# A change to a kernel

A Trainium2 kernel in raw Bass. Each change is traced through the code before it is run; then its result is given, and at the end why.

## The kernel

This version passes the check below. Parts that the changes do not touch are left out, as marked.

~~~python
from contextlib import ExitStack
import concourse.bass as bass
from concourse import mybir
F32 = mybir.dt.float32
F32R = mybir.dt.float32r
I32 = mybir.dt.int32
ALU = mybir.AluOpType
ACT = mybir.ActivationFunctionType
AX = mybir.AxisListType.X
P = 128
def build(nc, a, out):
    D = a["L0_tok_wte"].shape[1]
    _, _, HD = a["p_wp"].shape
    _, HP, DT = a["p_vt"].shape
    HEADS = 2 * HP
    _, _, G = a["p_wpg"].shape
    G -= D
    _, _, NE = a["p_ln"].shape
    NP = a["p_phi"].shape[2] // NE
    NG, _, W1C, HID = a["p_w1"].shape
    NB, S, _ = out.shape
    NL = a["p_ints"].shape[1] - 2 * NB * S // P - NB
    DB = D - P
    Q = 64
    KT = S // P
    NT = NB * KT
    C = S // Q
    SLOTS = C + 1
    PC = P + 2 * DB + 2
    CB1, CB2 = P, P + DB
    XC = P + 2 * DB
    NX = NB * (KT + 1)
# ... lines 33 to 46 left out
    def sb(name, shape, dt=F32, where=None, side="left"):
        return (where or ctx).enter_context(nc.sbuf_tensor(name, shape, dt, side=side))
    def sem(name):
        return ctx.enter_context(nc.semaphore(name))
    with ctx:
# ... lines 52 to 85 left out
                names.append(sb(f"{tile}{b}", [P, S], F32R, where))
        attn0, front0, tops = ExitStack(), ExitStack(), ExitStack()
        keys(0, attn0)
        tok = sb("tok", [P, NX, D], where=front0)
        wpAh = sb("wpAh", [P, HD], F32R, front0)
        wpAl = sb("wpAl", [P, HD], F32R, front0)
        wpB1 = sb("wpB1", [P, HD], F32R, front0)
        wpB2 = sb("wpB2", [DB + 2, HD], F32R, front0)
        front0.close()
        queries(0, attn0)
        attn0.close()
        ec0 = sb("ec0", [P, KT, NS])
        top = sb("top", [P, NS], where=tops)
        ctop = sb("ctop", [P, NS], where=tops)
        tops.close()
        ct = sb("ct", [P, 2, KT, P])
        attn1, front1 = ExitStack(), ExitStack()
        keys(1, attn1)
        sq = sb("sq", [P, 2, HD], where=front1)
        qw = sb("qw", [P, 2, HD], where=front1)
        qm = sb("qm", [P, 2, HD], where=front1)
        wpT = sb("wpT", [P, 2, HD], where=front1)
        wvT = sb("wvT", [P, 2, HD], where=front1)
        woT = sb("woT", [P, HP, D], where=front1)
        front1.close()
        queries(1, attn1)
        attn1.close()
        ec1 = sb("ec1", [P, KT, NS])
        xs = sb("xs", [P, ST, 2 * P])
        values = ExitStack()
        pr = sb("pr", [P, NT, W2N], where=values)
        values.close()
        xsT = sb("xsT", [P, 2, NE, NB, NP])
        front, biases = ExitStack(), ExitStack()
        ints = sb("ints", [P, NX + NT + NL], I32, front)
        idsf = sb("idsf", [P, NT + NL], where=front)
        eq = sb("eq", [P, NT, NL], where=front)
        mask = sb("mask", [P, NT], where=front)
        msum = sb("msum", [P, 1], where=front)
        ones = sb("ones", [P, P], where=front)
        cnt = sb("cnt", [P, 4], where=front)
        xh = sb("xh", [P, 3, XC], where=front)
        xm = sb("xm", [P, NT, D + 1], where=front)
        nmean = sb("nmean", [P, NT], where=front)
        ss = sb("ss", [P, NT, HEADS], where=front)
        fac = sb("fac", [P, NT, HEADS], where=front)
        wT = sb("wT", [P, 3, 2, PC], where=front)
        wTq, wTk, wTv = (wT[:, y] for y in range(3))
        wpg = sb("wpg", [P, 2, D + G], where=front)
# ... lines 135 to 140 stand in the diff
        bs = sb("bs", [P, 2, HD], where=front)
        cc = sb("cc", [P, 2, D], where=front)
        cols = sb("cols", [P, 9 + NT + D], where=front)
        gamA, gamB, gamR = (cols[:, c:c + 1] for c in range(3))
        betA, betB = cols[:, 3:5], cols[0:DB, 5:7]
        valid, bproj = cols[:, 9:9 + NT], cols[:, 9 + NT:9 + NT + D]
        XH = sb("XH", [P, 2, NB * SLOTS * Q], F32R, front)
        XL = sb("XL", [P, 2, NB * SLOTS * Q], F32R, front)
        x1t = sb("x1t", [P, 3, XC], where=front)
        nAh = sb("nAh", [P, D], F32R, front)
        nAl = sb("nAl", [P, D], F32R, front)
        nB1 = sb("nB1", [P, D], F32R, front)
        nB2 = sb("nB2", [DB + 2, D], F32R, front)
        front.close()
        RING = 4
        W1N, W2C = W1C * HID, GE * HC * D
        XN = 1 + P + 2 * DB
        late, params = ExitStack(), ExitStack()
        zz = sb("zz", [P, 2, S], where=late)
        scs = sb("scs", [P, S], where=late)
        et = sb("et", [P, KT, P], where=late)
        uP = sb("uP", [P, NB, D], F32R, late)
        gw = sb("gw", [P, NT, P], where=params)
        phsq = gw[:].rearrange("p i c -> p (i c)").rearrange("p (h n) -> p h n", h=2)
        phT = sb("phT", [P, 2, NS], where=params)
        params.close()
        lsr = sb("lsr", [P, KT, NS], where=late)
        ph = sb("ph", [P, 3, NS], F32R, late)
        phAh, phAl, phB = ph[:, 0, :], ph[:, 1, :], ph[:, 2, :]
        x2a = sb("x2a", [P, KT, XN], where=late)
        X2H = sb("X2H", [P, 2, 2, P], F32R, late)
        X2L = sb("X2L", [P, 2, 2, P], F32R, late)
        self_ = sb("self_", [P, NE], where=biases)
        bdup = sb("bdup", [P, HID + D], where=biases)
        gm = sb("gm", [P, NT], where=biases)
        gs = sb("gs", [P, NT], where=biases)
        pss = sb("pss", [P, 2, NP], where=biases)
        prs = sb("prs", [P, 2, NP], where=biases)
        KV = XC + W2N
        sb("beyond", [P, W1N + W2C - NE - HID - D - 2 * NT - 4 * NP - 4 * KV], where=biases)
        kv = [sb(f"kv{part}", [rows, KV], F32R, biases) for part, rows in (("Ah", P), ("Al", P), ("B1", P), ("B2", DB + 2))]
        kAh, kAl, kB1, kB2 = (t[:, 0:XC] for t in kv)
        vAh, vAl, vB1, vB2 = (t[:, XC:KV] for t in kv)
        biases.close()
        late.close()
        second, experts = ExitStack(), ExitStack()
        x2b = sb("x2b", [P, KT, XN], where=second)
        second.close()
        AREA = 2 * S + S + KT * P + NB * D + KT * NS + 3 * NS + KT * XN + 8 * P
# ... lines 190 to 206 left out
        def bank(k, n=1):
            return ps[:, k:k + n, :].rearrange("p k c -> p (k c)")
        names = """in_ids in_tok in_wp in_attn in_mix in_phi barrier v_chain a_chain p_chain x1l_zeroed
              ones_ready half_ready mask_ready cnt_filled cnt_ready front_stats front_rstd xh_ready xT_filled xh_copied xl_ready
# ... lines 211 to 221 left out
        GR = NX // 2
# ... lines 223 to 245 left out
        ON_DVE = [(b, k) for b in range(NB) for k in range(KT) if (b, k) not in ON_POOL]
        def logit_bank(i):
            return 2 * (i % 2) if i < KT else 0
        def x2T_bank(i):
            return 4 + i % 2 if i < KT else 2 + i % 2
        def acc_bank(b, j):
            return bank(j if b else 4 + j)
        def slot_sums(b, j):
            return acc_bank(b, j).rearrange("p (t c) -> p t c", c=256)
        def ec(i):
            return (ec1 if i >= KT else ec0)[:, i % KT, :]
        def ls(b, k):
            return lsr[:, k % 4 if b else k, :]
        def ls_free(eng, b, k):
            if b:
                eng.wait_ge(m["dispatched"], k + 1)
        def shifted(eng, b, k):
            if (b, k) in ON_POOL:
                eng.wait_ge(m["d_shifted"], ON_POOL.index((b, k)) + 1)
            else:
                eng.wait_ge(m["d_shifted_v"], ON_DVE.index((b, k)) + 1)
        def half_of(blk):
            b, hf = divmod(blk, S // 512)
            return b, slice(hf * 512, (hf + 1) * 512)
        def x2(i):
            return x2a[:, i, :] if i < KT else x2b[:, i - KT, :]
        def pass_tiles(s):
            if FIRST_PASS <= s < FIRST_PASS + KT // PER_PASS:
                return [PER_PASS * (s - FIRST_PASS) + k for k in range(PER_PASS)]
            return []
        SETUP = ["beta", "kA", "kB1", "kB2", "nB2", "nB1", "nA", "vA", "vB1", "vB2"]
        SETUP_BANK = [7, 7, 6, 7, 6, 4, 5, 5, 6, 5]
        at = {n: k for k, n in enumerate(SETUP)}
        PARTS = {"A": (0, P), "B1": (CB1, P), "B2": (CB2, DB + 2)}
        def setup_bank(name):
            return bank(SETUP_BANK[at[name]])
        def tok_of(i):
            return (i // KT) * (KT + 1) + i % KT
        def q_bank(i):
            return bank((2, 3, 6)[i % 3])
        def h_bank(i):
            return bank((0, 1, 2, 7)[i % 4])
        def store_half(eng, jj):
            o4 = out.rearrange("b (q k j) d -> b q j k d", k=KT, j=2)
            for i in range(0, NT, 4):
                b, k = divmod(i, KT)
                eng.wait_ge(m["yp_taken"], NT * (ST - 1) + i + 4)
                eng.dma_start(o4[b, :, jj, k:k + 4, :], res[jj * Q:(jj + 1) * Q, i:i + 4, :]).then_inc(m["stored"], 16)
        @block.sync
# ... lines 295 to 307 stand in the diff
            sp.dma_start(lnT[:], a["p_ln"]).then_inc(m["in_phi"], 16)
            sp.wait_ge(m["pr_filled"], NT)
            sp.dma_start(self_[:], a["c_sel"]).then_inc(m["in_phi"], 16)
            sp.dma_start(bdup[:], a["p_bias"]).then_inc(m["in_phi"], 16)
            def load_w1(g):
                r = g % RING
                sp.dma_start(w1r[r], a["p_w1"][g]).then_inc(w1_loaded[r], 16)
            def load_w2(g):
                r = g % RING
                sp.dma_start(w2r[r], a["p_w2"][g]).then_inc(w2_loaded[r], 16)
            sp.wait_ge(m["bias_ready"], 1)
            load_w1(0)
            load_w2(0)
            sp.wait_ge(m["pair_done"], PAIRS)
            for g in (1, 2):
                load_w1(g)
                load_w2(g)
            meet(sp, 1)
            load_w1(3)
            load_w2(3)
            for g in range(NG - RING):
                sp.wait_ge(m["hid_filled"], g + 1)
                load_w1(g + RING)
                sp.wait_ge(m["y_ready"], g + 1)
                load_w2(g + RING)
            store_half(sp, 0)
            sp.wait_ge(m["stored"], 16 * 2 * NT // 4)
        @block.gpsimd
        def _(pool):
            pc = [0]
            def link(ins):
                pc[0] += 1
                ins.then_inc(m["p_chain"], 1)
                pool.wait_ge(m["p_chain"], pc[0])
            nc.gpsimd.memset(mhalf[:], -0.5)
            nc.gpsimd.memset(ones[:], 1.0).then_inc(m["ones_ready"], 1)
            pool.wait_ge(m["ones_ready"], 1)
            pool.wait_ge(m["in_ids"], 16)
            def gather(g):
                if g >= GR:
                    rows_in(pool, g - GR)
                nc.gpsimd.indirect_dma_start(
                    tok[:, g, :], None, a["L0_tok_wte"], bass.IndirectOffsetOnAxis(ap=ints[:, g:g + 1], axis=0)
                ).then_inc(gathered[g % GR], 16)
            def front_factors(lo, hi):
                t = slice(lo, hi)
                pool.wait_ge(m["front_stats"], hi)
                link(nc.gpsimd.tensor_tensor(rstd[:, t], ve[:, t], mhalf[:, 0:hi - lo], ALU.pow))
                nc.gpsimd.tensor_tensor(nmr[:, t], nmean[:, t], rstd[:, t], ALU.mult).then_inc(m["front_rstd"], hi - lo)
            def masked(i):
                pool.wait_ge(m["xh_ready"], i + 1)
                nc.gpsimd.tensor_scalar(xm[:, i, 0:D], xh[:, i % 3, 0:D], mask[:, i:i + 1], None, ALU.mult
                                        ).then_inc(m["xm_ready"], 1)
            for g in range(3):
# ... lines 362 to 378 stand in the diff
            def rsqrt(i, eps):
                link(nc.gpsimd.tensor_scalar(ve[:, i:i + 1], mv[:, i, 1:2], eps, None, ALU.add))
                return nc.gpsimd.tensor_tensor(rstd[:, i:i + 1], ve[:, i:i + 1], mhalf[:, 0:1], ALU.pow)
            def ln_factors(i, eps, done):
                link(rsqrt(i, eps))
                nc.gpsimd.tensor_scalar(nmr[:, i:i + 1], mv[:, i, 0:1], rstd[:, i:i + 1], -1.0,
                                        ALU.mult, ALU.mult).then_inc(done, 1)
            for i in range(NT):
                pool.wait_ge(m["h_stats"], i + 1)
                ln_factors(i, 1e-5, m["h_rstd"])
            nc.gpsimd.memset(gw[:], 0.0).then_inc(m["half_ready"], 1)
            pool.wait_ge(m["half_ready"], 1)
            for b in range(NB):
                pool.wait_ge(m["qp_filled"], QPS * (b + 1))
                nc.gpsimd.memset(X1L[b][DB:P, 1, :].bitcast(F32), 0.0).then_inc(m["x1l_zeroed"], 1)
            pool.wait_ge(m["x1l_zeroed"], NB)
            link(nc.gpsimd.memset(x2a[:, :, 0:1], 1.0))
            nc.gpsimd.memset(X2L[DB:P, :, 1, :].bitcast(F32), 0.0).then_inc(m["ones_written"], 1)
            pool.wait_ge(m["ones_written"], 1)
            pool.wait_ge(m["ph_summed"], 1)
            link(nc.gpsimd.tensor_scalar(prs[:], pss[:], 1e-6, None, ALU.add))
            nc.gpsimd.tensor_tensor(prs[:].rearrange("p c k -> p (c k)"), prs[:].rearrange("p c k -> p (c k)"),
                                    mhalf[:, 0:2 * NP], ALU.pow).then_inc(m["ph_rsqrt"], 1)
            def x2_factors(i):
                pool.wait_ge(m["f_stats"], i + 1)
                ln_factors(i, 1e-5, m["f_rstd"])
            def all_tokens_top():
                pool.wait_ge(m["top_ready"], KT - 1)
                nc.gpsimd.partition_all_reduce(ctop[:], top[:], P, bass.bass_isa.ReduceOp.max).then_inc(m["ctop_ready"], 1)
                pool.wait_ge(m["ctop_ready"], 1)
            def xs_factors(b, j):
                t = slice(2 * j, 2 * j + 2)
                pool.wait_ge(m["xs_stats"], PAIRS * b + j + 1)
                link(nc.gpsimd.tensor_tensor(xve[:, b, t], xve[:, b, t], mhalf[:, 0:2], ALU.pow))
                nc.gpsimd.tensor_tensor(xnb[:, b, t], xnb[:, b, t], xve[:, b, t], ALU.mult).then_inc(m["xs_rstd"], 1)
            def shift(b, k):
                pool.wait_ge(m["ctop_ready"], b + 1)
                ls_free(pool, b, k)
                nc.gpsimd.tensor_tensor(ls(b, k), ec(b * KT + k), ctop[:], ALU.subtract).then_inc(m["d_shifted"], 1)
            for s in range(1, NT + 1):
                x2_factors(s - 1)
                if s == FIRST_PASS + KT // PER_PASS - 1:
                    all_tokens_top()
                if s >= FIRST_PASS + KT // PER_PASS + 1:
                    for k in range(2):
                        n = 2 * (s - FIRST_PASS - KT // PER_PASS - 1) + k
                        if n < 4:
                            shift(*ON_POOL[n])
            pool.wait_ge(m["et_filled"], 2 * NT)
            nc.gpsimd.memset(x2b[:, :, 0:1], 1.0).then_inc(m["ones_written"], 1)
            for j in range(PAIRS):
                xs_factors(0, j)
            for x in ON_POOL[4:]:
                shift(*x)
            for j in range(PAIRS):
                xs_factors(1, j)
            meet(pool, 1)
            def choose(g):
                if g >= PB:
                    pool.wait_ge(m["y_filled"], g - PB + 1)
                nc.gpsimd.tensor_copy(pick[:, g % PB, :].rearrange("p (e r) -> p e r", e=GE),
                                      sel[:, GE * g:GE * (g + 1)].bitcast(F32).unsqueeze(2).broadcast_to([P, GE, NB * NP])
                                      ).then_inc(m["pick_ready"], 1)
            for g in range(PB):
                choose(g)
            for g in range(NG):
                t = g // 2
                if g + PB < NG:
                    choose(g + PB)
                pool.wait_ge(ys_stored[g % YB], 16 * (g // YB + 1))
                if t >= YR and g % 2 == 0:
                    pool.wait_ge(m["yp_filled"], NT * (t - YR + 1))
                rows = slice((g % 2) * GE * NP, (g % 2 + 1) * GE * NP)
                y4 = ys_dram[g].rearrange("(j b s) d -> b j s d", b=NB, s=NP)
                for b in range(NB):
                    nc.gpsimd.dma_start(ys[rows, t % YR, b, :], y4[b]).then_inc(ys_loaded[t % YR], 16)
        @block.tensor
        def _(pe):
            mm = nc.tensor.matmul
            def filled(ins):
                ins.then_inc(m["setup_filled"], 1)
            def product(dst, xH, xL, wAh, wAl, wB1, wB2):
                mm(dst, xH(0, P), wAh, start=True, stop=False)
                mm(dst, xH(0, P), wAl, start=False, stop=False)
                mm(dst, xL(0, P), wAh, start=False, stop=False)
                mm(dst, xH(1, P), wB1, start=False, stop=False)
                return mm(dst, xL(1, DB + 2), wB2, start=False, stop=True)
            def fill(name, free):
                if free:
                    pe.wait_ge(m["setup_taken"], free)
                return setup_bank(name)
            def prepare(name, free):
                lo, n = PARTS[name[1:]]
                pe.wait_ge(m["in_attn"], 16 * 2)
                d = fill(name, free)
                if name[0] == "k":
                    mm(d[0:n, 0:XC + 1], wTq[:, 0, lo:lo + n], wTk[:, 0, 0:XC + 1], start=True, stop=False)
                    last = mm(d[0:n, 0:XC + 1], wTq[0:DB, 1, lo:lo + n], wTk[0:DB, 1, 0:XC + 1], start=False, stop=True)
                else:
# ... lines 478 to 489 stand in the diff
                pe.wait_ge(m["xl_ready"], NT)
                d = bank(half)
                mm(d[0:n, :], cc[:, 0, lo:lo + n], wpT[:, 0, :], start=True, stop=False)
                mm(d[0:n, :], cc[0:DB + 1, 1, lo:lo + n], wpT[0:DB + 1, 1, :], start=False, stop=True
                   ).then_inc(m["bp_filled"], 1)
            pe.wait_ge(m["in_tok"], 16 * 2)
            pe.wait_ge(m["in_wp"], 16)
            d = setup_bank("beta")
            mm(d[DB:DB + 2, :], betA, wpT[:, 0, :], start=True, stop=False)
            last = mm(d[DB:DB + 2, :], betB, wpT[0:DB, 1, :], start=False, stop=True)
# ... lines 500 to 506 stand in the diff
            gram = bank(4)[:, 0:HP * DT].rearrange("p (t c) -> p t c", t=HP)
            cpr = bank(5)
            def tok_T(i):
                pe.wait_ge(m["xh_ready"], i + 1)
                if i >= 2:
                    pe.wait_ge(m["xl_ready"], i - 1)
                d = bank(i % 2)
                nc.tensor.transpose(d[:, 0:P], xh[:, i % 3, 0:P], ident[:])
                nc.tensor.transpose(d[:, P:2 * P], xh[:, i % 3, P:P + 2 * DB], ident[:]).then_inc(m["xT_filled"], 1)
            def cprime(i):
                nxt = tok_of(i) + 1
                pe.wait_ge(m["xm_ready"], i + 1)
                rows_in(pe, nxt)
                mm(cpr[:, 0:D], xm[:, i, 0:P], tok[:, nxt, :], start=(i == 0), stop=False, skip_group_check=True)
                mm(cpr[0:DB + 1, 256:256 + D], xm[:, i, P:D + 1], tok[:, nxt, :], start=False, stop=False,
                   skip_group_check=True).then_inc(m["cprime_done"], 1)
            def q_proj(i):
                b, k = divmod(i, KT)
                pe.wait_ge(m["xl_ready"], i + 1)
                if i >= 3:
                    pe.wait_ge(m["qw_ready"], i - 2)
                else:
                    pe.wait_ge(m["beta_ready"], 1)
                if i == 1:
                    pe.wait_ge(m["cnt_ready"], 1)
                c = slots(b, 2 * k + 1)
                product(q_bank(i), lambda h, n: XH[0:n, h, c], lambda h, n: XL[0:n, h, c],
                        wpAh[:], wpAl[:], wpB1[:], wpB2[:]).then_inc(m["q_filled"], 1)
            def grams(i):
                pe.wait_ge(m["qw_ready"], i + 1)
                for h in range(HEADS):
                    t, r = divmod(h, 2)
                    c = slice(h * DT, (h + 1) * DT)
                    last = mm(gram[r * DT:(r + 1) * DT, t, :], qw[:, i % 2, c], qm[:, i % 2, c], start=(i == 0 and t == 0),
                              stop=False, skip_group_check=True)
                last.then_inc(m["gram_done"], 1)
            pe.wait_ge(m["xl_ones"], 1)
            for s in range(1, NT + 5):
                if 3 <= s < NT + 3:
                    q_proj(s - 3)
                if s < NT + 1:
                    tok_T(s - 1)
                if 2 <= s < NT + 2:
                    cprime(s - 2)
                if s == NT + 3:
                    weigh(1)
                if 5 <= s:
                    grams(s - 5)
                if s == NT + 2:
                    weigh(0)
            prepare("kA", 1)
            pe.wait_ge(m["in_mix"], 16 * 5)
            pe.wait_ge(m["bs_ready"], 2)
            for t in range(HP):
                c = slice(t * P, (t + 1) * P)
                mm(bank(5)[:, c], wvT[:, 0, c], bs[:, 0, c], start=True, stop=False)
                last = mm(bank(5)[:, c], wvT[0:DB, 1, c], bs[0:DB, 1, c], start=False, stop=True)
            last.then_inc(m["update_done"], 1)
            pe.wait_ge(m["r1_ready"], 1)
            for r in range(2):
                rows = slice(r * DT, (r + 1) * DT)
                for t in range(HP):
                    last = mm(bank(r)[rows, t * DT:(t + 1) * DT], vt[rows, t, :], r1[rows, t, :], start=True, stop=True)
            last.then_inc(m["traces_done"], 1)
            prepare("kB1", 0)
            pe.wait_ge(m["tt_ready"], 1)
            for odd in range(2):
                for t in range(odd, HP, 2):
                    lo = t // 2 * 256
                    for r in range(2):
                        rows = slice(r * DT, (r + 1) * DT)
# ... lines 578 to 584 stand in the diff
            for name, free in (("nB2", at["kB1"] + 1), ("nB1", 0), ("nA", 0)):
                lo, n = PARTS[name[1:]]
                d = fill(name, free)
                for t in range(HP):
                    last = mm(d[0:n, 0:D], wpn[:, t, lo:lo + n], mm_[:, t, :], start=(t == 0), stop=(t == HP - 1))
                filled(last)
            pe.wait_ge(m["setup_taken"], at["nA"] + 1)
            pe.wait_ge(m["wn_ready"], NB)
            def mixed(i):
                b, k = divmod(i, KT)
                if i >= 4:
                    pe.wait_ge(m["x1_ready"], i - 3)
                    pe.wait_ge(m["h_taken"], i - 3)
                c = slots(b, 2 * k)
                product(h_bank(i)[:, 0:D], lambda h, n: XH[0:n, h, c], lambda h, n: XL[0:n, h, c],
                        nAh[:], nAl[:], nB1[:], nB2[:]).then_inc(m["h_filled"], 1)
            def x1_T(i):
                pe.wait_ge(m["x1_ready"], i + 1)
                if i >= 2:
                    pe.wait_ge(m["x1l_ready"], i - 1)
                d = bank(3 + i % 2)
                nc.tensor.transpose(d[:, 0:P], x1t[:, i % 3, 0:P], ident[:])
                nc.tensor.transpose(d[:, P:2 * P], x1t[:, i % 3, P:P + 2 * DB], ident[:]).then_inc(m["x1T_filled"], 1)
            def value_proj(i):
                pe.wait_ge(m["x1l_ready"], i + 1)
                if i == 0:
                    pe.wait_ge(m["setup_taken"], len(SETUP))
                if i >= 2:
                    pe.wait_ge(m["pr_taken"], i - 1)
                b, k = divmod(i, KT)
                c = slice(k * P, (k + 1) * P)
                product(bank(5 + i % 2)[:, 0:W2N], lambda h, n: X1H[b][0:n, h, c], lambda h, n: X1L[b][0:n, h, c],
                        vAh, vAl, vB1, vB2).then_inc(m["pr_filled"], 1)
            pe.wait_ge(m["xl_ones"], 1 + NB)
            for s in range(NT + 5):
                if s < NT:
                    mixed(s)
                if s == 0:
                    prepare("vA", 0)
                if s == 1:
                    prepare("vB1", 0)
                if 3 <= s < NT + 3:
                    x1_T(s - 3)
                if s == 3:
                    prepare("vB2", at["vA"] + 1)
                if 5 <= s:
                    value_proj(s - 5)
            def query(j):
                blk, c0 = divmod(j, 2)
                w = slice(P, XC) if c0 else slice(0, P)
# ... lines 635 to 644 left out
                mm(d, kB2[:, w], X1L[b][0:DB + 2, 1, n], start=False, stop=True).then_inc(m["qp_filled"], 1)
# ... lines 646 to 666 left out
            def scores(i, held):
                b, k = divmod(i, KT)
                n = slice(k * P, (k + 1) * P)
# ... lines 670 to 677 left out
                for hf in range(2):
                    d = bank(hf)
                    c = slice(hf * 512, (hf + 1) * 512)
# ... lines 681 to 690 left out
                for hf in range(2):
                    d = bank(2 + hf)
                    c = slice(hf * 512, (hf + 1) * 512)
# ... lines 694 to 711 left out
            def attend(i):
                b, k = divmod(i, KT)
                n = slice(k * P, (k + 1) * P)
# ... lines 715 to 735 left out
            def logits(i):
# ... lines 737 to 744 left out
                for hf in range(2):
                    d = bank(logit_bank(i) + hf)
                    c = slice(hf * 512, (hf + 1) * 512)
# ... lines 748 to 918 left out
        def _(act):
# ... lines 920 to 950 left out
            def round_up(name, scale, Ah, B1, B2, n):
                act.wait_ge(m["setup_filled"], at[name] + 1)
                d = setup_bank(name)
# ... lines 954 to 961 left out
            def round_k(name):
                Ah, _, B1, B2 = (t[:, 0:XC + 1] for t in kv)
                round_up(name, (SCALE, SCALE, SCALE), Ah, B1, B2, XC + 1)
            def round_v(name):
                Ah, _, B1, B2 = (t[:, XC + 1:KV] for t in kv)
# ... lines 967 to 972 left out
            sc.activation(aw[:, 3:4], ones[:, 0:1], ACT.Copy, scale=ones[:, 1:2])
            act.wait_ge(m["in_tok"], 16 * 2)
            act.wait_ge(m["in_wp"], 16)
            sc.activation(wpAh[:], wpT[:, 0, :], ACT.Copy, scale=gamA).then_inc(m["wp_hi"], 1)
            sc.activation(wpB1[:], wpT[:, 1, :], ACT.Copy, scale=gamB).then_inc(m["wp_hi"], 1)
            sc.activation(wpB2[0:DB, :], wpT[0:DB, 1, :], ACT.Copy, scale=gamB[0:DB])
            act.wait_ge(m["setup_filled"], 1)
            sc.copy(wpB2[DB:DB + 2, :], setup_bank("beta")[DB:DB + 2, :]).then_inc(m["setup_hi"], 1)
            act.wait_ge(m["mask_ready"], 1)
# ... lines 982 to 995 left out
            for r in range(2):
                rows = slice(r * DT, (r + 1) * DT)
                last = sc.copy(tt[rows, :, :], bank(5)[rows, :].rearrange("p (t c) -> p t c", t=HP)[:, :, r * DT:(r + 1) * DT])
# ... lines 999 to 1001 left out
            last = sc.copy(mm_[:, 0:HP:2, :], bank(2).rearrange("p (t c) -> p t c", t=2)[:, :, 0:D])
            last.then_inc(m["mm_ready"], 1)
            round_k("kB2")
            for name in SETUP[4:7]:
                round_n(name)
            sc.activation(aw[:, 1:2], ones[:, 0:1], ACT.Gelu)
# ... lines 1008 to 1182 left out
                sc.activation(hs[:, g % 2, :], bank(0)[:, 0:HID], ACT.Gelu).then_inc(m["hid_gelu"], 1)
            def c_turn(u):
                act.wait_ge(m["cT_filled"], u + 1)
                if u >= 2:
                    act.wait_ge(m["yp_filled"], KT * (u - 1))
                sc.copy(ct[:, u % 2].rearrange("p k c -> p (k c)"), bank(3, 2)).then_inc(m["cT_copied"], 1)
            gelus(0)
            for s in range(NG + LAG):
                if s + 1 < NG:
                    gelus(s + 1)
                if LAG - 1 <= s < NG + LAG - 1:
                    c_turn(s - LAG + 1)
                if s < NG:
                    act.wait_ge(m["y_ready"], s + 1)
                    sc.dma_start(ys_dram[s], ysb[:, s % YB, :]).then_inc(ys_stored[s % YB], 16)
            store_half(act, 1)
        @block.vector
        def _(dve):
            v = nc.vector
            vc = [0]
            def link(ins):
                vc[0] += 1
                ins.then_inc(m["v_chain"], 1)
                dve.wait_ge(m["v_chain"], vc[0])
            def bc(ap, shape):
                return ap.broadcast_to(shape)
            def f(ap):
                return ap.bitcast(F32)
            v.memset(f(XL[DB:P, 1, :]), 1.0).then_inc(m["xl_ones"], 1)
            dve.wait_ge(m["in_ids"], 16)
            link(v.tensor_copy(idsf[:], ints[:, NX:NX + NT + NL]))
            link(v.tensor_tensor(eq[:], bc(idsf[:, 0:NT].unsqueeze(2), [P, NT, NL]),
                                 bc(idsf[:, NT:NT + NL].unsqueeze(1), [P, NT, NL]), ALU.is_equal))
            link(v.tensor_reduce(mask[:], eq[:], AX, ALU.max))
            dve.wait_ge(m["in_tok"], 16 * 2)
            link(v.tensor_tensor(mask[:], mask[:], valid, ALU.mult))
            v.tensor_reduce(msum[:], mask[:], AX, ALU.add).then_inc(m["mask_ready"], 1)
            def remainder(out_, d, scale, hi):
                return v.scalar_tensor_tensor(out_, d, scale, f(hi), ALU.mult, ALU.subtract)
            def round_off(name, scale, Ah, Al, B1, B2, n):
                dve.wait_ge(m["setup_hi"], at[name] + 1)
                d = setup_bank(name)
                part = name[1:]
                if part == "A":
                    last = remainder(Al, d[:, 0:n], scale[0], Ah)
                elif part == "B1":
                    last = remainder(B1[DB:P, :], d[DB:P, 0:n], scale[1], B1[DB:P, :])
                else:
# ... lines 1231 to 1237 stand in the diff
            def round_v(name):
                round_off(name, [1.0] * 4, *(t[:, XC + 1:KV] for t in kv), D + G)
            def round_n(name):
                round_off(name, (gamA, gamB[DB:P], gamR[DB:DB + 2], gamR[DB:DB + 1]), nAh[:], nAl[:], nB1[:], nB2[:], D)
            def stats(i):
                rows_in(dve, tok_of(i))
                link(v.bn_stats(st6[:, i, :], tok[:, tok_of(i), :]))
                link(v.bn_aggr(mv[:, i, :], st6[:, i, :]))
                v.tensor_scalar(nmean[:, i:i + 1], mv[:, i, 0:1], -1.0, None, ALU.mult)
                v.tensor_scalar(ve[:, i:i + 1], mv[:, i, 1:2], 1e-5, None, ALU.add).then_inc(m["front_stats"], 1)
            stats(0)
            dve.wait_ge(m["wp_hi"], 1)
            remainder(wpAl[:], wpT[:, 0, :], gamA, wpAh[:])
            dve.wait_ge(m["wp_hi"], 2)
            link(remainder(wpB1[DB:P, :], wpT[DB:P, 1, :], gamB[DB:P], wpB1[DB:P, :]))
            stats(1)
            dve.wait_ge(m["setup_hi"], 1)
            beta_row = setup_bank("beta")[DB:DB + 2, :]
            link(v.tensor_tensor(wpB2[DB:DB + 2, :], beta_row, f(wpB2[DB:DB + 2, :]), ALU.subtract))
# ... lines 1257 to 1262 stand in the diff
            v.tensor_scalar(cnt[:, 3:4], cnt[:, 1:2], TRACE_LR, None, ALU.mult).then_inc(m["cnt_ready"], 1)
            def lo_parts(i):
                b, k = divmod(i, KT)
                lo = (b * SLOTS + 2 * k + 1) * Q
                dve.wait_ge(m["xh_copied"], i + 1)
                d = bank(i % 2)
                v.tensor_tensor(XL[:, 0, lo:lo + P], d[:, 0:P], f(XH[:, 0, lo:lo + P]), ALU.subtract)
                ins = v.tensor_tensor(XL[0:DB, 1, lo:lo + P], d[0:DB, P:2 * P], f(XH[0:DB, 1, lo:lo + P]), ALU.subtract)
                ins.then_inc(m["xl_ready"], 1)
            def wrap(b):
                dve.wait_ge(m["xl_ready"], (b + 1) * KT)
                z, e = b * SLOTS * Q, (b * SLOTS + SLOTS - 1) * Q
                v.tensor_copy(XH[:, :, z + 1:z + Q], f(XH[:, :, e:e + Q - 1]))
                v.tensor_copy(XL[:, :, z + 1:z + Q], f(XL[:, :, e:e + Q - 1]))
                v.memset(f(XH[:, :, z:z + 1]), 0.0)
                v.memset(f(XL[:, :, z:z + 1]), 0.0).then_inc(m["wn_ready"], 1)
            def norms(i):
                dve.wait_ge(m["q_squared"], i + 1)
                v.tensor_reduce(ss[:, i, :], sq[:, i % 2, :].rearrange("p (h c) -> p h c", h=HEADS), AX,
                                ALU.add).then_inc(m["q_normed"], 1)
                dve.wait_ge(m["q_normed"], i + 1)
                link(v.tensor_scalar(ss[:, i, :], ss[:, i, :], 1e-16, None, ALU.max))
                link(v.reciprocal(fac[:, i, :], ss[:, i, :]))
            def erase_q(i):
                dve.wait_ge(m["qm_ready"], i + 1)
                if i >= 2:
                    dve.wait_ge(m["gram_done"], i - 1)
# ... lines 1290 to 1295 stand in the diff
                if 2 <= s < NT + 2:
                    lo_parts(s - 2)
                if s == NT + 2:
                    dve.wait_ge(m["cprime_done"], NT)
                    v.tensor_scalar(cc[:, 0, :], bank(5)[:, 0:D], gamA, cnt[:, 3:4], ALU.mult, ALU.mult)
                    v.tensor_scalar(cc[0:DB + 1, 1, :], bank(5)[0:DB + 1, 256:256 + D], gamR[0:DB + 1], cnt[0:DB + 1, 3:4],
                                    ALU.mult, ALU.mult).then_inc(m["cc_ready"], 1)
# ... lines 1303 to 1313 stand in the diff
                        v.tensor_scalar(eyeP[rows, :], ident[rows, rows], TRACE_DECAY, None, ALU.mult)
            dve.wait_ge(m["gram_done"], NT)
            v.scalar_tensor_tensor(r1[:], bank(4)[:, 0:HP * DT].rearrange("p (t c) -> p t c", t=HP), cnt[:, 2:3],
                                   bc(eyeP[:].unsqueeze(1), [P, HP, DT]), ALU.mult, ALU.add).then_inc(m["r1_ready"], 1)
            wrap(1)
            round_k("kA")
            def traces(k):
                return bank(k)[:, 0:HP * DT].rearrange("p (t c) -> p t c", t=HP)
            dve.wait_ge(m["update_taken"], 1)
            dve.wait_ge(m["traces_done"], 1)
            v.tensor_tensor(tt[0:DT], traces(0)[0:DT], tt[0:DT], ALU.add)
            v.tensor_tensor(tt[DT:P], traces(1)[DT:P], tt[DT:P], ALU.add).then_inc(m["tt_ready"], 1)
            round_k("kB1")
            dve.wait_ge(m["mix_done"], 2)
            v.tensor_copy(mm_[:, 1:HP:2, :], bank(3).rearrange("p (t c) -> p t c", t=2)[:, :, 0:D]).then_inc(m["mm_ready"], 1)
            round_k("kB2")
            for name in SETUP[4:7]:
                round_n(name)
            def logits_of(b):
                t = slice(b * KT, (b + 1) * KT)
                return t, pr[:, t, 1 + D:W2N]
            def shift_groups(b):
                t, logit = logits_of(b)
                dve.wait_ge(m["g_gelu"], b + 1)
                link(v.tensor_reduce(gm[:, t], logit, AX, ALU.max))
                v.tensor_tensor(logit, logit, bc(gm[:, t].unsqueeze(2), [P, KT, G]), ALU.subtract).then_inc(m["g_shifted"], 1)
            def norm_groups(b):
                t, logit = logits_of(b)
                dve.wait_ge(m["g_exp"], b + 1)
                link(v.tensor_reduce(gs[:, t], logit, AX, ALU.add))
                link(v.reciprocal(gs[:, t], gs[:, t]))
                dve.wait_ge(m["half_ready"], 1)
                v.tensor_tensor(gw[:, t, 0:G], logit, bc(gs[:, t].unsqueeze(2), [P, KT, G]), ALU.mult)
                v.tensor_tensor(gw[:, t, DB:DB + G], logit, bc(gs[:, t].unsqueeze(2), [P, KT, G]), ALU.mult
                                ).then_inc(m["gw_ready"], 1)
            dve.wait_ge(m["xl_ones"], 1 + NB)
            for s in range(NT + 4):
                if s in (1, 2, 4):
                    round_v({1: "vA", 2: "vB1", 4: "vB2"}[s])
                if s == KT + 7:
                    shift_groups(0)
                if s >= 4:
                    i = s - 4
                    b, k = divmod(i, KT)
                    c = slice(k * P, (k + 1) * P)
                    dve.wait_ge(m["x1h_ready"], i + 1)
                    d = bank(3 + i % 2)
                    v.tensor_tensor(X1L[b][:, 0, c], d[:, 0:P], f(X1H[b][:, 0, c]), ALU.subtract)
                    v.tensor_tensor(X1L[b][0:DB, 1, c], d[0:DB, P:2 * P], f(X1H[b][0:DB, 1, c]), ALU.subtract
# ... lines 1363 to 1519 left out
            def xs_stats(b, j):
                t = slice(2 * j, 2 * j + 2)
# ... lines 1522 to 1534 left out
            def xsT_tiles(b, j):
                dve.wait_ge(m["xsT_filled"], PAIRS * b + j + 1)
                e = slice(2 * EPT * j, 2 * EPT * (j + 1))
# ... lines 1538 to 1632 left out
def front_packs(x, links, gamma, beta, w_proj, w_val, w_out, traces, w_qkv, b_qkv, w_aproj, b_aproj, w_gp, phi):
# ... lines 1634 to 1658 left out
    packs = {"p_ints": np.concatenate([ids, mids, rows], axis=1), "p_cols": np.concatenate(cols, axis=1),
             "p_wp": chunks(w_proj.T, 2), "p_wpn": by_pair(widened(w_proj)), "p_wv": chunks(w_val.T),
             "p_wo": by_pair(w_out.T), "p_vt": by_pair(traces.reshape(hd, -1)), "p_qkv": np.stack(qkv, axis=1),
             "p_wpg": chunks(np.concatenate([w_aproj, w_gp], axis=1)),
# ... lines 1663 to 1684 left out
~~~

## The check

Each version is built for the chip and then run in the instruction-level simulator with its race detector on. The run must end, and the outputs must be finite and agree with the reference within bounds. A version can fail by a data race, a semaphore race, a deadlock, NaN or inf, wrong values, a read of memory that it has not written, or a refusal by the build. The simulator fills memory that was never written with NaN and refuses most reads of bytes that still belong to an earlier tile.

## Change 1, to the kernel above

~~~diff
--- before.py
+++ after.py
@@ -135,6 +135,7 @@
         wpn = sb("wpn", [P, HP, PC], where=front)
         vt = sb("vt", [P, HP, DT], where=front)
         eyeP = sb("eyeP", [P, DT], where=front)
+        bpair = sb("bpair", [P, 2 * HP], where=front)
         r1 = sb("r1", [P, HP, DT], where=front)
         tt = sb("tt", [P, HP, DT], where=front)
         mm_ = sb("mm", [P, HP, D], where=front)
@@ -295,13 +296,16 @@
         def _(sp):
             sp.dma_start(ints[:], a["p_ints"]).then_inc(m["in_ids"], 16)
             sp.dma_start(wpT[:], a["p_wp"]).then_inc(m["in_wp"], 16)
-            sp.wait_ge(m["front_stats"], 2)
+            sp.wait_ge(m["front_stats"], 6)
             sp.dma_start(wT[:], a["p_qkv"]).then_inc(m["in_attn"], 16)
-            sp.dma_start(wpg[:], a["p_wpg"]).then_inc(m["in_attn"], 16)
+            sp.wait_ge(m["front_stats"], 8)
             sp.dma_start(wvT[:], a["p_wv"]).then_inc(m["in_mix"], 16)
             sp.dma_start(vt[:], a["p_vt"]).then_inc(m["in_mix"], 16)
+            sp.wait_ge(m["front_stats"], 10)
+            sp.dma_start(wpn[:], a["p_wpn"]).then_inc(m["in_mix"], 16)
+            sp.wait_ge(m["front_stats"], 12)
             sp.dma_start(woT[:], a["p_wo"]).then_inc(m["in_mix"], 16)
-            sp.dma_start(wpn[:], a["p_wpn"]).then_inc(m["in_mix"], 16)
+            sp.dma_start(wpg[:], a["p_wpg"]).then_inc(m["in_attn"], 16)
             sp.dma_start(aw[:, 0:1], a["L0_attn_alpha"].broadcast_to([P, 1])).then_inc(m["in_mix"], 16)
             sp.wait_ge(m["h_filled"], 1)
             sp.dma_start(phT[:], a["p_phi"]).then_inc(m["in_phi"], 16)
@@ -362,17 +366,18 @@
                 gather(g)
             front_factors(0, 1)
             gather(3)
+            gather(4)
             front_factors(1, 3)
-            gather(4)
+            pool.wait_ge(m["mask_ready"], 1)
+            masked(0)
             gather(5)
             gather(6)
-            pool.wait_ge(m["mask_ready"], 1)
-            for i in range(NT):
-                if i + 7 < NX:
-                    gather(i + 7)
-                if i % 2 == 0 and i + 3 < NT:
-                    front_factors(i + 3, min(i + 5, NT))
+            for i in range(1, NT):
+                if i + 6 < NX:
+                    gather(i + 6)
                 masked(i)
+                if i % 2 and i + 2 < NT:
+                    front_factors(i + 2, min(i + 4, NT))
             pool.wait_ge(m["xm_ready"], NT)
             for b in range(NB):
                 nc.gpsimd.memset(X1L[b][DB:P, 1, :].bitcast(F32), 1.0).then_inc(m["xl_ones"], 1)
@@ -478,12 +483,6 @@
                     mm(d[0:n, 0:D + G], wTv[:, 0, lo:lo + n], wpg[:, 0, :], start=True, stop=False)
                     last = mm(d[0:n, 0:D + G], wTv[0:DB, 1, lo:lo + n], wpg[0:DB, 1, :], start=False, stop=True)
                 filled(last)
-            def beta_of_pairs():
-                d = setup_bank("kB2")[:, 400:400 + 2 * HP]
-                for t in range(HP):
-                    c = slice(t * P, (t + 1) * P)
-                    mm(d[:, 2 * t:2 * t + 2], wpT[:, 0, c], betA, start=True, stop=False)
-                    mm(d[:, 2 * t:2 * t + 2], wpT[0:DB, 1, c], betB, start=False, stop=True)
             def weigh(half):
                 lo, n = ((0, P), (P, DB))[half]
                 pe.wait_ge(m["cc_ready"], 1)
@@ -500,7 +499,12 @@
             filled(last)
             pe.wait_ge(m["mask_ready"], 1)
             pe.wait_ge(m["ones_ready"], 1)
-            mm(bank(3)[:, 0:1], ones[:], msum[:], start=True, stop=True).then_inc(m["cnt_filled"], 1)
+            mm(bank(3)[:, 0:1], ones[:], msum[:], start=True, stop=True)
+            for t in range(HP):
+                c, o = slice(t * P, (t + 1) * P), slice(2 + 2 * t, 4 + 2 * t)
+                mm(bank(3)[:, o], wpT[:, 0, c], betA, start=True, stop=False)
+                last = mm(bank(3)[:, o], wpT[0:DB, 1, c], betB, start=False, stop=True)
+            last.then_inc(m["cnt_filled"], 1)
             def slots(b, s):
                 lo = (b * SLOTS + s) * Q
                 return slice(lo, lo + P)
@@ -578,7 +582,6 @@
                         last = mm(bank(2 + odd)[rows, lo:lo + D], tt[rows, t, :], woT[rows, t, :], start=True, stop=True)
                 last.then_inc(m["mix_done"], 1)
             pe.wait_ge(m["setup_taken"], at["kA"] + 1)
-            beta_of_pairs()
             prepare("kB2", at["kA"] + 1)
             pe.wait_ge(m["mm_ready"], 2)
             pe.wait_ge(m["setup_taken"], at["kB2"] + 1)
@@ -1231,7 +1234,7 @@
                     link(remainder(B2[DB:DB + 2, :], d[DB:DB + 2, 0:n], scale[2], B2[DB:DB + 2, :]))
                     last = v.tensor_scalar(B2[DB:DB + 1, :], d[DB:DB + 1, 0:n], scale[3], None, ALU.mult)
                 if name == "kB2":
-                    last = v.tensor_copy(wpn[:, :, XC:PC], setup_bank(name)[:, 400:400 + 2 * HP].rearrange("p (t c) -> p t c", c=2))
+                    last = v.tensor_copy(wpn[:, :, XC:PC], bpair[:].rearrange("p (t c) -> p t c", c=2))
                 last.then_inc(m["setup_taken"], 1)
             def round_k(name):
                 round_off(name, [SCALE] * 4, *(t[:, 0:XC + 1] for t in kv), XC + 1)
@@ -1257,6 +1260,7 @@
             v.tensor_copy(wpB2[DB:DB + 1, :], beta_row[0:1]).then_inc(m["beta_ready"], 1)
             stats(2)
             dve.wait_ge(m["cnt_filled"], 1)
+            v.tensor_copy(bpair[:], bank(3)[:, 2:2 + 2 * HP])
             link(v.tensor_scalar(cnt[:, 0:1], bank(3)[:, 0:1], float(HEADS), 1.0, ALU.mult, ALU.max))
             link(v.reciprocal(cnt[:, 1:2], cnt[:, 0:1]))
             v.tensor_scalar(cnt[:, 2:3], cnt[:, 1:2], -TRACE_DECAY * ERASE_LR, None, ALU.mult)
@@ -1290,6 +1294,10 @@
                 v.tensor_tensor(qw[:, i % 2, :].rearrange("p (h c) -> p h c", h=HEADS),
                                 q_bank(i).rearrange("p (h c) -> p h c", h=HEADS),
                                 bc(fac[:, i, :].unsqueeze(2), [P, HEADS, DT]), ALU.mult).then_inc(m["qw_ready"], 1)
+            def ahead(s):
+                if s <= 4:
+                    return {2: [3, 4], 3: [5], 4: [6, 7]}.get(s, [])
+                return [s + 3] if s + 3 < NT else []
             dve.wait_ge(m["xl_ones"], 1)
             dve.wait_ge(m["cnt_ready"], 1)
             for s in range(NT + 4):
@@ -1303,11 +1311,11 @@
                 if 4 <= s:
                     norms(s - 4)
                     erase_q(s - 4)
-                if s + 3 < NT:
-                    stats(s + 3)
+                for i in ahead(s):
+                    stats(i)
                 if s == KT + 2:
                     wrap(0)
-                if s == NT:
+                if s == NT + 1:
                     v.tensor_copy(wpT[DB:DB + 1, 1, :], beta_row[0:1]).then_inc(m["setup_taken"], 1)
                     for r in range(2):
                         rows = slice(r * DT, (r + 1) * DT)
~~~

### Trace

1. Hunks in order.
- Tiles: `bpair` [P, 2*HP] enters `front`.
- SP: DMAs of `wT`, `wvT`, `vt`, `wpn`, `woT`, `wpg` are reordered behind `front_stats` 6, 8, 10, 12.
- Pool: gathers, `front_factors` and `masked` are interleaved anew.
- PE: `beta_of_pairs` and its call go. Its products move to bank 3, columns 2 on, before `cnt_filled`.
- DVE: `wpn[:, :, XC:PC]` now comes from `bpair`, copied out of bank 3 after `cnt_filled`. `ahead(s)` schedules `stats`. The `s == NT` block moves to `s == NT + 1`.

2. Sizes. `phsq` views NT*P as 2*NS, and halves of 512 appear throughout, which fits S=1024, KT=8, NT=16, NB=2, NX=18, GR=9. DB=64 follows from transposing 2*DB columns onto P partitions, so D=192, XC=256, PC=258. `mm_[:, 0:HP:2, :]` takes two tiles from a bank, so HP=4, and `bpair` has 8 columns.

3. Does `bpair` move a front tile onto a live one? It adds 32 bytes. `late` restarts at the base of `front`, and `kv`, written while `front` lives, sits above `late` and `beyond`. Front is about 20764 + 2G + 18NL words; `kv` starts at late (about 18824) + W1N + W2C - 4KV. W1N and W2C depend on dimensions not printed, so the total cannot be formed. Growth is 8 words, and later tiles stay 4-byte aligned.

4. SP. `front_stats` rises by one per `stats(i)` to 16, so 6, 8, 10 and 12 are reachable if DVE runs. Does anything before `stats(11)` need these loads? In the printed PE code the first use of `in_attn` is `prepare("kA", 1)` after the token loop, with `pe.wait_ge(m["in_attn"], 16 * 2)`. That is the full count, so it does not matter that `wpg` arrives last. The only printed `in_mix` wait is `16 * 5`, again all five DMAs. ACT waits in left-out lines cannot be checked for partial counts.

5. Pool, by hand. Gathers 0, 1, 2; factors(0,1); gathers 3, 4; factors(1,3); masked(0); gathers 5, 6. Then i=1: gather 7, masked 1, factors(3,5). i=2: gather 8, masked 2. i=3: gather 9, masked 3, factors(5,7). i=11: gather 17, masked 11, factors(13,15). i=13: masked 13, factors(15,16). i=15: masked 15. Every gather 0 to 17 and every factor 0 to 15 occurs once. `rows_in(pool, g - GR)` still precedes gathers 9 to 17.

6. `ahead`: stats 0, 1, 2 come before the loop. s=2 gives 3, 4; s=3 gives 5; s=4 gives 6, 7; s=5 gives 8; s=12 gives 15; later none. All sixteen occur once and in order, so `front_stats` counts tiles truly.

7. Can these orders lock? factors(1,3) needs `front_stats` 3, that is `stats(2)`. Ahead of it DVE waits for `wp_hi` and `setup_hi`, which come from ACT and the PE beta product, and for row 2 from gather 2. None needs a later Pool instruction. factors(3,5) needs `stats(4)`, at s=2 behind `lo_parts(0)`. That needs `xh_copied` 1, hence tile 0; masked(1) needs tile 1, whose factors are already issued. Tile 3 then becomes available for `lo_parts(3)` at s=5.

8. Next trips. factors(5,7) needs `stats(6)`, at s=4 behind `lo_parts(2)`, `norms(0)` and `erase_q(0)`. Those need tile 2 transposed, q_proj(0) and ACT's square and qm of tile 0. PE at s=3 issues `q_proj(0)` (needs `xl_ready` 1), then `tok_T(2)`; neither needs tile 5. In the steady state, factors(k,k+2) for k of 7 or more needs `stats(k+1)` at s=k-2, behind `erase_q(k-6)`. For k=5 it is behind `erase_q(0)`, one tile tighter. If ACT normalised tile 5 before issuing qm of tile 0, there would be a cycle. ACT's loop order is in left-out lines, and no printed line shows it doing so.

9. Rows. `stats(8)` reads tok 9, gathered at Pool i=3 after masked(2); DVE wants it at s=5. `stats(15)` reads tok 16, gathered at i=10 after masked(9), wanted at s=12. `stats(7)` reads tok 7, gathered at i=1. `cprime(8)` reads tok 10, gathered at i=4, before masked(8). No row waits on a tile that needs it.

10. Bank 3 products. `mm(bank(3)[:, o], wpT[:, 0, c], betA, start=True, stop=False)`: K=128, M=128, N=2, followed by K=64 with `betB`. o runs over 2:4, 4:6, 6:8, 8:10. Does each start damage column 0 or an earlier pair? The Trainium skill's PSUM page says `first_mm` clears the written bits of the bank, not the data. Each pair finishes before the next start, and column 0 is never accumulated again, so the values stand. `wpT` and `cols` are covered by the earlier PE waits on `in_wp` 16 and `in_tok` 32, already used by the beta product.

11. The increment sits on the last matmul. The TensorE page says matmuls complete in program order, so `cnt_filled` covers all nine products. DVE waits for it before `v.tensor_copy(bpair[:], bank(3)[:, 2:2 + 2 * HP])`: all 128 partitions and columns 2:10 are written, one PSUM input, SBUF output, which is legal.

12. Who writes bank 3 next? `q_bank(1)` is bank 3, and `if i == 1: pe.wait_ge(m["cnt_ready"], 1)` guards it. The `bpair` copy has no increment of its own, but `cnt_ready` is on a later DVE instruction, after two `link` waits. The PSUM page calls the VectorE queue strict FIFO, and those links follow the copy, so its bank read is done. q_proj(0) uses bank 2, no collision.

13. Later `bpair` read. `wpn[:, :, XC:PC]` is [P,4,2], and `bpair` viewed with c=2 is [P,4,2]. Many linked DVE instructions separate its write and read. Is the `wpn` DMA ahead of this overwrite? kB2's `setup_hi` follows PE work issued after `in_mix` 80, so yes. PE reads `wpn` for nB2 after `setup_taken` reaches kB2+1, which this copy increments as `last`.

14. Removing `beta_of_pairs` leaves the `setup_taken` wait and `prepare("kB2", at["kA"] + 1)` in place. Nothing else printed reads bank 7 columns 400 to 407.

15. The moved block writes `wpT[DB:DB + 1, 1, :]` at s=17 and gives `setup_taken` 1. `weigh` reads row DB only after `cc_ready`, given at s=18, later on DVE. `prepare("kA", 1)` comes after the PE loop and waits for 1. Of `wpT[:, 1]` the pair products read only `wpT[0:DB, 1]`, disjoint from row 64. `eyeP` is written at s=17 and read by `r1` after the linked norms of s=18 and 19.

16. Weighing: no printed line gives a fault. The riskiest new access is the `bpair` copy from bank 3, closed before q_proj(1) by the `cnt_ready` wait. The residual risk is ACT's unseen loop order against the tighter `stats(6)`, plus the unseen space margin. The forecast is a pass.

Verdict before the run: it passes the check (chance of passing: 84 in 100).

### Result

The version passed the check. It also gave the right result on a Trainium2 chip.

## Why change 1 passed

A near version failed with a data race:

~~~text
RaceCondition: Single-core race (core 0)
WRITE(tok) without proper synchronization with prior op WRITE(tok) that updates gathered8 to 32, but this WRITE only waited on gathered8 >= 16. Both are SDMA packets (numbered per (queue, engine) ring, over the whole run, in the order their producers registered them): prior is packets on SWDGE queue 0 (qPoolDynamic) engines 0,1,2,3,4,5,6,7,8,9,10,11,12,13,14,15 (#17 on engine 0); current is packets on SWDGE queue 0 (qPoolDynamic) engines 0,1,2,3,4,5,6,7,8,9,10,11,12,13,14,15 (#18 on engine 0): same ring (engine 0), but no packet from #17 up to (not including) #18 carries DMB or WB, and a bit o [cut]
[cut]
~~~

From that version to this one:

~~~diff
--- before.py
+++ after.py
@@ -379,5 +379,4 @@
                 if i % 2 and i + 2 < NT:
                     front_factors(i + 2, min(i + 4, NT))
-            gather(NX - 1)
             pool.wait_ge(m["xm_ready"], NT)
             for b in range(NB):
~~~

The result most easily breaks where Pool's gathers are reindexed. `gather(g)` writes `tok[:, g, :]`, increments `gathered[g % GR]` and, for g >= GR, first calls `rows_in(pool, g - GR)`. That covers the previous user of the same semaphore only if each g is issued once.

With NX=18 and GR=9, gathers 0 to 6 come before the loop. `if i + 6 < NX: gather(i + 6)` then gives 7 at i=1 through 17 at i=11. Gathers 8 and 17 share `gathered8` and bring it to 16 and 32.

The near version also had `gather(NX - 1)` after the loop, a second gather 17. Its guard again waited for row 8, which the message shows as `gathered8 >= 16`, while the earlier write of the same `tok` row "updates gathered8 to 32". Two writes to one row were therefore unordered, although on one ring. The rule comes from the message; the DMA page agrees that the same queue does not order two DMAs and that the completion semaphore does. The passing version has no such line. The loop bound already reaches 17, so every row has one writer.

For the other new access, bank 3, the `cnt_ready` wait at `if i == 1:` holds `q_proj(1)` until the `bpair` copy has been followed by linked DVE instructions.

The trace in hindsight. The forecast was right. Step 5 decided the place that the near version broke: it lists the gathers and finds 0 to 17 once each, with `rows_in(pool, g - GR)` before 9 to 17. Step 16 ranked the `bpair` copy as riskier.

Step 14 is false: "Nothing else printed reads bank 7 columns 400 to 407". `setup_bank("beta")` is bank 7, and `sc.copy(wpB2[DB:DB + 2, :], setup_bank("beta")[DB:DB + 2, :])` reads all 512 columns of rows 64 and 65, as `beta_row` also does. Those are beta's own products, so nothing breaks.

Steps 4 and 8 rested on ACT's left-out lines, and step 3 on a space total that could not be formed. The pass settles these for this build and run: it was built, did not hang and raced nowhere.

To carry over. When a prefetch loop of gathers is reindexed, list every index issued before, in and after the loop: a repeated index writes its row twice, and a guard on the index GR earlier does not order the two writes.
